# Sine range reduction of the filter network reworked across the vector and scalar engine programs

A Trainium2 kernel in raw Bass, reviewed for correctness before it was run.

## The reference

~~~python
import numpy as np
import jax
import jax.numpy as jnp
def _softmax(x, axis=-1):
    return jax.nn.softmax(x, axis=axis)
def _gelu(x):
    return jax.nn.gelu(x, approximate=True)
def _silu(x):
    return jax.nn.silu(x)
def _sigmoid(x):
    return jax.nn.sigmoid(x)
def _layernorm(x, axis=-1, eps=1e-05):
    m = jnp.mean(x, axis=axis, keepdims=True)
    v = jnp.var(x, axis=axis, keepdims=True)
    return (x - m) / jnp.sqrt(v + eps)
def _scatter_add(tgt, idx, src, axis=0):
    return tgt.at[idx].add(src)
def _segment_sum(src, seg, n):
    return jax.ops.segment_sum(src, seg, n)
kernel_name = 'mk_seq_postln_d1_jaxref_r4_62a1d0'
def setup_inputs(seed: int=0):
    np.random.seed(seed)
    _w = jnp.asarray
    def _L0_attn_setup():
        import jax, jax.numpy as jnp
        import numpy as np
        import math
        B = 2
        D_MODEL = 512
        L_MAX = 1024
        FILTER_ORDER = 64
        EMB_DIM = 3
        SHORT_K = 3
        def _pos_emb(L):
            t = jnp.linspace(0.0, 1.0, L)[:, None]
            t_resc = jnp.linspace(0.0, L - 1.0, L)
            w = 2.0 * math.pi * t_resc / L
            bands = (EMB_DIM - 1) // 2
            f = jnp.linspace(0.0001, bands - 1.0, bands)
            ang = f[None, :] * w[:, None]
            z = jnp.concatenate([t, jnp.cos(ang), -jnp.sin(ang)], axis=-1)
            return (z, t)
        def _filter_k(L, w0, b0, freq, w1, b1, w2, b2, w3):
            z, t = _pos_emb(L)
            h = jnp.sin(freq * (z @ w0.T + b0))
            h = jnp.sin(freq * (h @ w1.T + b1))
            h = jnp.sin(freq * (h @ w2.T + b2))
            h = h @ w3.T
            max_decay = math.log(0.01) / 0.3
            min_decay = math.log(0.01) / 1.5
            deltas = jnp.linspace(min_decay, max_decay, h.shape[-1])
            decay = jnp.exp(-t * jnp.abs(deltas)[None, :])
            return (h * decay).T
        def _fftconv(u, k, bias):
            L = u.shape[-1]
            n = 2 * L
            k_f = jnp.fft.rfft(k, n=n) / n
            u_f = jnp.fft.rfft(u, n=n)
            y = jnp.fft.irfft(u_f * k_f, n=n, norm='forward')[..., :L]
            return y + u * bias[:, None]
        key = jax.random.key(seed)
        ks = jax.random.split(key, 16)
        D = D_MODEL
        def n(k, shape, scale=0.02):
            return jax.random.normal(k, shape, dtype=jnp.float32) * scale
        return {'x': jax.random.normal(ks[0], (B, L_MAX, D), dtype=jnp.float32), 'in_proj_w': n(ks[1], (3 * D, D)), 'in_proj_b': n(ks[2], (3 * D,)), 'short_w': n(ks[3], (3 * D, 1, SHORT_K), 0.3), 'short_b': n(ks[4], (3 * D,), 0.1), 'mlp_w0': n(ks[5], (FILTER_ORDER, EMB_DIM), 0.5), 'mlp_b0': n(ks[6], (FILTER_ORDER,), 0.5), 'sin_freq': jnp.ones((1, FILTER_ORDER), dtype=jnp.float32), 'mlp_w1': n(ks[7], (FILTER_ORDER, FILTER_ORDER), 0.1), 'mlp_b1': n(ks[8], (FILTER_ORDER,), 0.1), 'mlp_w2': n(ks[9], (FILTER_ORDER, FILTER_ORDER), 0.1), 'mlp_b2': n(ks[10], (FILTER_ORDER,), 0.1), 'mlp_w3': n(ks[11], (D, FILTER_ORDER), 0.1), 'filter_bias': jax.random.normal(ks[12], (D,), dtype=jnp.float32), 'out_proj_w': n(ks[13], (D, D)), 'out_proj_b': n(ks[14], (D,))}
    _L0_attn_in = _L0_attn_setup()
    def _L0_ffn_setup():
        import jax, jax.numpy as jnp
        import numpy as np
        DIM = 512
        HID = 1408
        ZERO_POINT = 128.0
        def _qlinear(x, wq, scale):
            W = (wq.astype(jnp.float32) - ZERO_POINT) * scale[:, None]
            return jnp.einsum('bsd,hd->bsh', x, W)
        key = jax.random.key(seed)
        ks = jax.random.split(key, 7)
        B, S = (4, 512)
        sg = jax.random.uniform(ks[1], (HID,)) * (0.02 / np.sqrt(DIM)) + 0.0001
        su = jax.random.uniform(ks[3], (HID,)) * (0.02 / np.sqrt(DIM)) + 0.0001
        sd = jax.random.uniform(ks[5], (DIM,)) * (0.02 / np.sqrt(HID)) + 0.0001
        return {'x': jax.random.normal(ks[0], (B, S, DIM), dtype=jnp.float32), 'wq_gate': jax.random.randint(ks[2], (HID, DIM), 0, 64, dtype=jnp.int32), 's_gate': sg, 'wq_up': jax.random.randint(ks[4], (HID, DIM), 0, 64, dtype=jnp.int32), 's_up': su, 'wq_down': jax.random.randint(ks[6], (DIM, HID), 0, 64, dtype=jnp.int32), 's_down': sd}
    _L0_ffn_in = _L0_ffn_setup()
    _d = {'L0_attn_x': _L0_attn_in['x'], 'L0_attn_in_proj_w': _L0_attn_in['in_proj_w'], 'L0_attn_in_proj_b': _L0_attn_in['in_proj_b'], 'L0_attn_short_w': _L0_attn_in['short_w'], 'L0_attn_short_b': _L0_attn_in['short_b'], 'L0_attn_mlp_w0': _L0_attn_in['mlp_w0'], 'L0_attn_mlp_b0': _L0_attn_in['mlp_b0'], 'L0_attn_sin_freq': _L0_attn_in['sin_freq'], 'L0_attn_mlp_w1': _L0_attn_in['mlp_w1'], 'L0_attn_mlp_b1': _L0_attn_in['mlp_b1'], 'L0_attn_mlp_w2': _L0_attn_in['mlp_w2'], 'L0_attn_mlp_b2': _L0_attn_in['mlp_b2'], 'L0_attn_mlp_w3': _L0_attn_in['mlp_w3'], 'L0_attn_filter_bias': _L0_attn_in['filter_bias'], 'L0_attn_out_proj_w': _L0_attn_in['out_proj_w'], 'L0_attn_out_proj_b': _L0_attn_in['out_proj_b'], 'L0_ffn_wq_gate': _L0_ffn_in['wq_gate'], 'L0_ffn_s_gate': _L0_ffn_in['s_gate'], 'L0_ffn_wq_up': _L0_ffn_in['wq_up'], 'L0_ffn_s_up': _L0_ffn_in['s_up'], 'L0_ffn_wq_down': _L0_ffn_in['wq_down'], 'L0_ffn_s_down': _L0_ffn_in['s_down']}
    _x0 = _d['L0_attn_x']
    _d['L0_attn_x'] = jax.random.normal(jax.random.fold_in(jax.random.key(seed), 1), (8, 512, 512), dtype=_x0.dtype)
    del _x0
    return _d
def reference(L0_attn_x, L0_attn_in_proj_w, L0_attn_in_proj_b, L0_attn_short_w, L0_attn_short_b, L0_attn_mlp_w0, L0_attn_mlp_b0, L0_attn_sin_freq, L0_attn_mlp_w1, L0_attn_mlp_b1, L0_attn_mlp_w2, L0_attn_mlp_b2, L0_attn_mlp_w3, L0_attn_filter_bias, L0_attn_out_proj_w, L0_attn_out_proj_b, L0_ffn_wq_gate, L0_ffn_s_gate, L0_ffn_wq_up, L0_ffn_s_up, L0_ffn_wq_down, L0_ffn_s_down):
    def _L0_attn_ref(x, in_proj_w, in_proj_b, short_w, short_b, mlp_w0, mlp_b0, sin_freq, mlp_w1, mlp_b1, mlp_w2, mlp_b2, mlp_w3, filter_bias, out_proj_w, out_proj_b):
        import jax, jax.numpy as jnp
        import numpy as np
        import math
        B = 2
        D_MODEL = 512
        L_MAX = 1024
        FILTER_ORDER = 64
        EMB_DIM = 3
        SHORT_K = 3
        def _pos_emb(L):
            t = jnp.linspace(0.0, 1.0, L)[:, None]
            t_resc = jnp.linspace(0.0, L - 1.0, L)
            w = 2.0 * math.pi * t_resc / L
            bands = (EMB_DIM - 1) // 2
            f = jnp.linspace(0.0001, bands - 1.0, bands)
            ang = f[None, :] * w[:, None]
            z = jnp.concatenate([t, jnp.cos(ang), -jnp.sin(ang)], axis=-1)
            return (z, t)
        def _filter_k(L, w0, b0, freq, w1, b1, w2, b2, w3):
            z, t = _pos_emb(L)
            h = jnp.sin(freq * (z @ w0.T + b0))
            h = jnp.sin(freq * (h @ w1.T + b1))
            h = jnp.sin(freq * (h @ w2.T + b2))
            h = h @ w3.T
            max_decay = math.log(0.01) / 0.3
            min_decay = math.log(0.01) / 1.5
            deltas = jnp.linspace(min_decay, max_decay, h.shape[-1])
            decay = jnp.exp(-t * jnp.abs(deltas)[None, :])
            return (h * decay).T
        def _fftconv(u, k, bias):
            L = u.shape[-1]
            n = 2 * L
            k_f = jnp.fft.rfft(k, n=n) / n
            u_f = jnp.fft.rfft(u, n=n)
            y = jnp.fft.irfft(u_f * k_f, n=n, norm='forward')[..., :L]
            return y + u * bias[:, None]
        Bn, L, D = x.shape
        u = x @ in_proj_w.T + in_proj_b
        u = jnp.transpose(u, (0, 2, 1))
        uc = jax.lax.conv_general_dilated(u, short_w, window_strides=(1,), padding=[(SHORT_K - 1, SHORT_K - 1)], feature_group_count=3 * D, dimension_numbers=('NCH', 'OIH', 'NCH'))
        uc = uc[..., :L] + short_b[None, :, None]
        x0, x1, v = jnp.split(uc, 3, axis=1)
        k = _filter_k(L, mlp_w0, mlp_b0, sin_freq, mlp_w1, mlp_b1, mlp_w2, mlp_b2, mlp_w3)
        v = v * x1
        v = _fftconv(v, k, filter_bias)
        y = v * x0
        y = jnp.transpose(y, (0, 2, 1))
        return y @ out_proj_w.T + out_proj_b
    def _L0_ffn_ref(x, wq_gate, s_gate, wq_up, s_up, wq_down, s_down):
        import jax, jax.numpy as jnp
        import numpy as np
        DIM = 512
        HID = 1408
        ZERO_POINT = 128.0
        def _qlinear(x, wq, scale):
            W = (wq.astype(jnp.float32) - ZERO_POINT) * scale[:, None]
            return jnp.einsum('bsd,hd->bsh', x, W)
        gate = _qlinear(x, wq_gate, s_gate)
        gate = jax.nn.silu(gate)
        up = _qlinear(x, wq_up, s_up)
        return _qlinear(gate * up, wq_down, s_down)
    x = L0_attn_x
    x = _layernorm(x + _L0_attn_ref(x, L0_attn_in_proj_w, L0_attn_in_proj_b, L0_attn_short_w, L0_attn_short_b, L0_attn_mlp_w0, L0_attn_mlp_b0, L0_attn_sin_freq, L0_attn_mlp_w1, L0_attn_mlp_b1, L0_attn_mlp_w2, L0_attn_mlp_b2, L0_attn_mlp_w3, L0_attn_filter_bias, L0_attn_out_proj_w, L0_attn_out_proj_b), axis=-1)
    x = _layernorm(x + _L0_ffn_ref(x, L0_ffn_wq_gate, L0_ffn_s_gate, L0_ffn_wq_up, L0_ffn_s_up, L0_ffn_wq_down, L0_ffn_s_down), axis=-1)
    return x
_drawn_inputs = setup_inputs
def setup_inputs(seed=0):
    import zlib
    import numpy as np
    out = dict(_drawn_inputs(seed))
    spreads = {'L0_attn_sin_freq': (1.0, 0.6)}
    factors = {'L0_attn_in_proj_b': 8.0,
     'L0_attn_mlp_w0': 2.982,
     'L0_attn_mlp_b1': 8.0,
     'L0_attn_mlp_b2': 8.0,
     'L0_attn_filter_bias': 6.667,
     'L0_attn_out_proj_b': 3.006,
     'L0_ffn_s_gate': 5.956,
     'L0_ffn_s_up': 6.626,
     'L0_ffn_s_down': 3.072}
    for name, (base, spread) in spreads.items():
        noise = np.random.default_rng([zlib.crc32(name.encode()), seed]).standard_normal(out[name].shape)
        drawn = base * np.exp(spread * noise) if base else spread * noise
        out[name] = jnp.asarray(drawn.astype(out[name].dtype))
    for name, factor in factors.items():
        out[name] = (out[name] * factor).astype(out[name].dtype)
    return out
~~~

## The kernel before

This version passed the check below.

Parts that the change does not touch are left out, as marked.

~~~python
from contextlib import ExitStack
import concourse.bass as bass
from concourse import mybir
P = 128
NSEQ, L, D = 8, 512, 512
HID = 1408
TB = L // P
CB = D // P
HB = HID // P
TAPS = 3
ORDER = 64
HALVES = 2 * NSEQ
W = 2 * P
EPS = 1e-5
ZERO_POINT = 128.0
V, X1, X0 = 0, 1, 2
COLS = {V: 2, X1: 1, X0: 0}
MAGIC = 12582912.0
TWO_PI = 6.283185307179586
TWO_PI_HI = 6.28125
PI_BELOW = 3.1415925
LN1, LN2 = 0, 1
F32 = mybir.dt.float32
F32R = mybir.dt.float32r
F16 = mybir.dt.float16
BF16 = mybir.dt.bfloat16
I32 = mybir.dt.int32
ALU = mybir.AluOpType
ACT = mybir.ActivationFunctionType
NFLOAT, NCODE, CODE_SLOTS, TEMPS = 17, 35, 5, 4
def unit(n, beat):
    m, q = (n - 4, HB - 2 + beat) if beat < 2 else (n - 3, beat - 2)
    return (m, q) if 0 <= m < HALVES else None
def before(m, q):
    return (m, q - 1) if q else (m - 1, HB - 1)
PAIRS_OF_BEAT = [[(0, 0)], [(0, 1), (0, 2)], [(0, 3)], [(1, 1)], [(1, 2)], [(1, 3)], [(2, 2)], [(2, 3)], [(3, 3)], [], []]
PROJECTION_OF_BEAT = {1: (0, V), 2: (0, X1), 3: (1, V), 4: (1, X1), 5: (0, X0), 6: (1, X0)}
INVERSE_OF_BEAT = {2: 0, 5: 1, 8: 2}
SPECTRUM_OF_BEAT = {0: (0, 1), 3: (2,), 6: (3,)}
LAST = HALVES - 1
BY_DMA = range(1, HALVES - 3)
BY_SQUARES = range(2, NSEQ)
SQUARE = 32
def shared(n, beat):
    ips, out, steps = n < HALVES, 0 <= n - 2 < HALVES, []
    if beat == 0 and 0 <= n - 3 < HALVES and n - 3 not in BY_DMA:
        steps += [("x2t", n - 3, 0), ("x2t", n - 3, 1)]
    if beat in (6, 7) and out:
        steps += [("op", n - 2, beat - 6)]
    if beat in PROJECTION_OF_BEAT and ips:
        steps += [("ip", n, *PROJECTION_OF_BEAT[beat])]
    if beat in (7, 8) and ips and n not in (1, 2):
        steps += [("tv", n, beat - 7)]
# ... lines 54 to 57 left out
    if beat in INVERSE_OF_BEAT and 1 <= n <= HALVES:
        steps += [("iv", n - 1, INVERSE_OF_BEAT[beat])]
    if beat in (9, 10) and n % 2 == 1 and n + 1 < HALVES and (n + 1) // 2 not in BY_SQUARES:
        steps += [("xt", (n + 1) // 2, 2 * (beat - 9) + b) for b in range(2)]
    return steps
READER = {"ip": "conv", "iv": "y", "op": "ln1", "tv": "vsplit", "xt": "xsplit", "x2t": "x2split"}
# ... lines 64 to 70 left out
def beat_steps(n, beat):
    convs, out, ffn = 1 <= n <= HALVES, 0 <= n - 2 < HALVES, 0 <= n - 3 < HALVES
    done = 0 <= n - 4 < HALVES
    u = unit(n, beat)
    steps = []
# ... lines 76 to 100 left out
    steps += [("z", *at) for kind, *at in earlier if kind == "iv"]
    if beat == 3 and done:
        steps += [("ln2", n - 4, 0), ("x2add", n - 4, 0)]
    if beat == 3 and done and n >= HALVES:
# ... lines 105 to 154 left out
STAGE_OF_BEAT = {0: (2, 3), 1: (4, 5, 6), 2: (7, 8), 3: (9, 10), 4: (11, 12), 5: (13, 14), 6: (15, ), 7: (16, )}
SPEC_OF_BEAT = {(0, 6): 0, (0, 7): 1, (0, 8): 2, (1, 0): 3}
# ... lines 157 to 167 left out
FILLING = {
# ... lines 169 to 216 left out
EMPTYING = {
# ... lines 218 to 241 left out
def program():
    steps = [("warm", 0, 8), ("xt", 0, 0), ("xt", 0, 1), ("xsplit", 0, 0), ("xsplit", 0, 1), ("stage", 0), ("xt", 0, 2),
             ("xt", 0, 3), ("xsplit", 0, 2), ("xsplit", 0, 3), ("stage", 1), ("net", 0), ("arg", 0), ("bias", ),
             ("warm", 1, 6)]
    for n in range(HALVES + 4):
# ... lines 247 to 253 left out
def build(nc, x, win, wout, wg, wu, wd, fwd, shifted, inv, decay, z_pos, w0, w1, w2, w3, net_cols, fbias,
          conv_w, conv_cols, gate_cols, up_cols, down_row, out_row, identity, out):
    ctx = ExitStack()
    with ctx:
        def sb(name, shape, dt):
            return ctx.enter_context(nc.sbuf_tensor(name, shape, dt))
        def sem(name):
            return ctx.enter_context(nc.semaphore(name))
# ... lines 262 to 279 left out
        gate_scale, up_scale = (sb(f"{n}_scale", [P, HB], F32) for n in ("gate", "up"))
        net = sb("net", [P, 4], F32)
        minus_half = sb("minus_half", [P, 2], F32)
        xstage = sb("xstage", [P, TB, D], F32)
        turned = sb("turned", [P, L], F32)
        xT_hi, xT_lo = (sb(f"xT_{n}", [P, CB, L], F32R) for n in ("hi", "lo"))
        cv = sb("cv", [P, 2, L], F32)
        cx1 = sb("cx1", [P, L], F32)
        cx0 = sb("cx0", [P, CB, L], F32)
        vT_hi, vT_lo = (sb(f"vT_{n}", [P, TB, W], F32R) for n in ("hi", "lo"))
        acc = sb("acc", [P, TB, 2, W], F32)
        tmp = sb("tmp", [P, TEMPS, 2, W], F32)
        za_hi, za_lo = (sb(f"za_{n}", [P, 2, L], F32R) for n in ("hi", "lo"))
        zb_hi, zb_lo = (sb(f"zb_{n}", [P, 2, 2, P], F32R) for n in ("hi", "lo"))
        x2 = sb("x2", [P, TB, D], F32)
        x2T_hi, x2T_lo = (sb(f"x2T_{n}", [P, CB, L], F16) for n in ("hi", "lo"))
        hid = sb("hid", [P, 2, W], F32)
        parts = sb("parts", [P, 2, 2, D], F16)
        hid_hi, hid_lo = (sb(f"hid_{n}", [P, 2, W], F32R) for n in ("hi", "lo"))
        stats = sb("stats", [P, 2, 2, 6], F32)
        moments = sb("moments", [P, 2, 2, 2], F32)
        var_eps, rstd, shift = (sb(n, [P, 2, 2], F32) for n in ("var_eps", "rstd", "shift"))
        gate_up = [ctx.enter_context(nc.psum_tensor(f"gate_up{n}", [P, 2, W], F32)) for n in range(2)]
        down = [ctx.enter_context(nc.psum_tensor(f"down{n}", [P, D], F32)) for n in range(2)]
        spectrum = [ctx.enter_context(nc.psum_tensor(f"spectrum{n}", [P, 2, W], F32)) for n in range(2)]
        bank = [ctx.enter_context(nc.psum_tensor(f"bank{n}", [P, D], F32)) for n in range(2)]
        wd_scratch = nc.dram_tensor("wd_scratch", (HID, D), F32).ap()
        ident_in, consts_in, taps_in, late_in, decay_in = (sem(f"{n}_in") for n in ("ident", "consts", "taps", "late", "decay"))
        w3_in, inv_in, parts_set, zeros_set, w_in = (sem(n) for n in ("w3_in", "inv_in", "parts_set", "zeros_set", "w_in"))
        staged = [sem(f"staged{n}") for n in range(4)]
        code_in = [sem(f"code_in{n}") for n in range(CODE_SLOTS)]
        wd_saved = [sem(f"wd_saved{n}") for n in range(CODE_SLOTS)]
        wd_in = [sem(f"wd_in{n}") for n in range(3)]
        x_in = [sem(f"x_in{n}") for n in range(TB)]
        res_in = [sem(f"res_in{n}") for n in range(TB)]
        stored = [sem(f"stored{n}") for n in range(TB)]
        stage_hi, stage_used, code_done = sem("stage_hi"), sem("stage_used"), sem("code_done")
        bias_step, half_set, table_set = sem("bias_step"), sem("half_set"), sem("table_set")
        net_mm, net_step, net_sin = sem("net_mm"), sem("net_step"), sem("net_sin")
        k_mm, k_done, filt_mm, filt_done = sem("k_mm"), sem("k_done"), sem("filt_mm"), sem("filt_done")
        bank_ready, spectrum_ready = sem("bank_ready"), sem("spectrum_ready")
        gate_up_ready, down_done = sem("gate_up_ready"), sem("down_done")
        bank_read, made_done = [sem(f"bank_read{n}") for n in range(4)], sem("made_done")
        temp_added = sem("temp_added")
        x_hi_done, x_lo_done, x_turned = sem("x_hi_done"), sem("x_lo_done"), sem("x_turned")
        tap2_done, tap1_done, v1_done = sem("tap2_done"), sem("tap1_done"), sem("v1_done")
        v_hi_done, z_hi_done, z_lo_done = sem("v_hi_done"), sem("z_hi_done"), sem("z_lo_done")
        res_biased, x2_hi_done, x2_lo_done = sem("res_biased"), sem("x2_hi_done"), sem("x2_lo_done")
        x2t_in = sem("x2t_in")
        half_down, tail_added, tail_normed = sem("half_down"), sem("tail_added"), sem("tail_normed")
        silu_done, h_done, h_hi_done, h_lo_done = sem("silu_done"), sem("h_done"), sem("h_hi_done"), sem("h_lo_done")
        ln_stat, ln_mean, ln_var, ln_rstd, ln_shift, ln_done = (
            [sem(f"ln{w}_{n}") for w in (1, 2)] for n in ("stat", "mean", "var", "rstd", "shift", "done"))
        def f32(ap):
            return ap.bitcast(F32)
        def flat(ap):
            return ap.rearrange("p a b -> p (a b)")
        def rows(kb):
            return slice(kb * P, (kb + 1) * P)
        floats = []
        for h in range(2):
            for t in (V, X1, X0):
                for c in range(2):
                    at0 = COLS[t] * D + h * W + c * P
                    cs = slice(at0, at0 + P)
                    src = win[:, cs].rearrange("(a p) c -> p a c", p=P)
                    floats.append((src, win_hi[:, :, cs], win_lo[:, :, cs]))
            if h == 0:
                floats.append((fwd, fwd_hi[:, :], fwd_lo[:, :]))
        for kb in range(CB):
            floats.append((wout[rows(kb), :], wout_hi[:, kb, :], wout_lo[:, kb, :]))
        def float_slot(k):
            src, hi, _ = floats[k]
# ... lines 353 to 356 left out
        for a in range(0, HID, D):
            b = min(a + D, HID)
            for src, dst in ((wg, wg_sb), (wu, wu_sb)):
                for kb in range(CB):
                    codes.append((src[rows(kb), a:b], b - a, dst[:, kb, a:b]))
            for j in range(a // P, b // P):
                down_code[j] = len(codes)
                codes.append((wd[rows(j), :], D, None))
        code_slots = [flat(x2T_lo[:, 0:2, :].bitcast(F32)), flat(x2T_lo[:, 2:4, :].bitcast(F32)),
                      flat(x2T_hi[:, 2:4, :].bitcast(F32)), flat(hid[:, :, :]), flat(x2T_hi[:, 0:2, :].bitcast(F32))]
        saves_before = [[sum(codes[c][2] is None for c in range(n, k, CODE_SLOTS)) for k in range(NCODE + 1)]
                        for n in range(CODE_SLOTS)]
        assert len(floats) == NFLOAT and len(codes) == NCODE
# ... lines 370 to 373 left out
        filter_k = acc[:, :, :, :].rearrange("p d r c -> p d (r c)")
        arg = tmp[:, 0, 0, :].rearrange("p (a b) -> p a b", a=2)
        turns = tmp[:, 1, 0, :].rearrange("p (a b) -> p a b", a=2)
        def half_of(k):
            return slice(k * ORDER, (k + 1) * ORDER)
# ... lines 379 to 384 left out
        def last_use(index, k):
            return max((n for n in range(k) if bank_index[n] == index), default=None)
        def read_of(k):
            return bank_read[bank_index[k]], bank_index[:k + 1].count(bank_index[k])
        def row_tile(m, b):
            return (xstage if m >= HALVES - 2 else x2)[:, pair_block(m, b), :]
        def temp_of(step):
            return tmp[:, temp[step] % TEMPS, :, :]
        def z_of(n, i):
            if n % 2 == 0:
                return za_hi[:, :, rows(i)], za_lo[:, :, rows(i)]
            return zb_hi[:, i % 2, :, :], zb_lo[:, i % 2, :, :]
        def by_squares(s):
            return min(max(s - BY_SQUARES[0], 0), len(BY_SQUARES))
        def x_blocks(s):
            return TB * by_squares(s) + s - by_squares(s)
        def turned_block(kb):
            return xstage[:, kb - 1, :] if kb else turned[:, :]
        def by_dma(m):
# ... lines 404 to 408 left out
        def _(sp):
            def load_x(s, tb):
                if s - 1 in BY_SQUARES:
                    sp.wait_ge(x_lo_done, TB * by_squares(s - 1) + min(tb + 2, TB))
                elif s:
                    sp.wait_ge(bank_ready, use["xt", s - 1, tb] + 1)
                if s in BY_SQUARES:
                    for a in range(P // SQUARE):
                        at0 = tb * P + a * SQUARE
                        src = x[s * L:(s + 1) * L, at0:at0 + SQUARE].rearrange("(b j) i -> j b i", j=SQUARE)
                        dst = xstage[a * SQUARE:(a + 1) * SQUARE, tb, :].rearrange("j (b i) -> j b i", i=SQUARE)
                        sp.dma_start(dst, src).then_inc(x_in[tb], 16)
                else:
                    row = (s * TB + tb) * P
                    sp.dma_start(xstage[:, tb, :], x[row:row + P, :]).then_inc(x_in[tb], 16)
            def load_float(k):
                if k >= 4:
# ... lines 426 to 477 left out
            for kind, *at in steps:
                if kind == "xload":
                    load_x(*at)
                elif kind == "code":
                    k, = at
                    if codes[k][2] is None:
                        save_down(k)
                    if k and k - 1 + CODE_SLOTS < NCODE:
# ... lines 486 to 492 left out
                elif kind == "x2dma":
# ... lines 494 to 498 left out
                    if m >= 2:
                        sp.wait_ge(gate_up_ready, HB * (m - 1))
                    for part, dst, done in ((0, x2T_hi, x2_hi_done), (1, x2T_lo, x2_lo_done)):
                        for b in range(2):
                            sp.wait_ge(done, 2 * (m if part == 0 else by_dma(m)) + b + 1)
                            sp.dma_start_transpose(dst[:, :, rows(pair_block(m, b))], parts[:, b, part, :]).then_inc(x2t_in, 16)
                elif kind == "store":
# ... lines 506 to 513 left out
                elif kind == "resload":
                    m, b = at
                    tb = pair_block(m, b)
                    row = (m // 2 * TB + tb) * P
                    if m >= HALVES - 2:
                        sp.wait_ge(x_lo_done, TB * by_squares(NSEQ))
                        sp.dma_start(xstage[:, tb, :], x[row:row + P, :]).then_inc(x_in[tb], 16)
                        continue
                    if m >= 2:
                        sp.wait_ge(stored[tb], 16 * (m // 2))
                    else:
                        sp.wait_ge(stage_used, NFLOAT)
                    sp.dma_start(x2[:, tb, :], x[row:row + P, :]).then_inc(res_in[tb], 16)
            for tb in range(TB):
                sp.wait_ge(stored[tb], 16 * NSEQ)
        @block.scalar
        def _(act):
            A = nc.scalar.activation
            act.dma_start(down_scale[:3, :], z_pos).then_inc(consts_in, 16)
            act.wait_ge(zeros_set, 1)
            for k in range(2):
                act.dma_start(first_w[:, k, half_of(k)], w0).then_inc(consts_in, 16)
            for k in range(2):
                act.dma_start(net[half_of(k), :], net_cols).then_inc(consts_in, 16)
            for layer, w in ((1, w1), (2, w2)):
                for k in range(2):
                    act.dma_start(small_w[half_of(k), layer - 1, half_of(k)], w).then_inc(w_in, 16)
            act.wait_ge(half_set, 1)
            A(shift[:, 0, :], minus_half[:, :], ACT.Sin).then_inc(table_set, 1)
            for kind, *at in steps:
                if kind == "stage":
                    k, = at
                    act.wait_ge(staged[k % 4], 16 * (k // 4) + 16)
                    A(floats[k][1], float_slot(k), ACT.Copy).then_inc(stage_hi, 1)
                elif kind == "sin":
                    layer, = at
                    act.wait_ge(net_step, 6 * (layer + 1))
                    A(arg, arg, ACT.Sin).then_inc(net_sin, 1)
                elif kind == "spec":
                    d, r = at
                    act.wait_ge(filt_mm, 2 * d + r + 1)
                    A(filt[:, d, r, :], filter_banks[(2 * d + r) % 2], ACT.Copy).then_inc(filt_done, 1)
                elif kind == "code":
                    k, = at
                    _, cols, dst = codes[k]
                    slot = code_slots[k % CODE_SLOTS][:, :cols]
                    act.wait_ge(code_in[k % CODE_SLOTS], 16 * (k // CODE_SLOTS) + 16)
                    A(slot if dst is None else dst, slot.bitcast(I32), ACT.Copy, bias=-ZERO_POINT).then_inc(code_done, 1)
                elif kind == "xsplit":
                    s, tb = at
                    if s in BY_SQUARES:
                        act.wait_ge(x_turned, TB * by_squares(s) + tb + 1)
                        act.wait_ge(bank_ready, use["ip", 2 * s - 1, 1, X0] + 1)
                        A(xT_hi[:, tb, :], turned_block(tb), ACT.Copy).then_inc(x_hi_done, 1)
                    else:
                        k = use["xt", s, tb]
                        act.wait_ge(bank_ready, k + 1)
                        src = bank_of(k).rearrange("p (c t) -> p c t", c=CB)
                        A(xT_hi[:, :, rows(tb)], src, ACT.Copy).then_inc(x_hi_done, 1)
                elif kind == "conv":
                    n, c, t = at
                    q = COLS[t] * CB + 2 * (n % 2) + c
                    k = use["ip", n, c, t]
                    act.wait_ge(bank_ready, k + 1)
                    if t == V and n > 0:
                        act.wait_ge(bank_ready, use["tv", n - 1, 1] + 1)
                    elif t == X1:
                        act.wait_ge(v1_done, 2 * n + c)
                    elif t == X0 and n == 1:
                        act.wait_ge(filt_mm, 2 * TB)
                    elif t == X0 and n >= 2:
# ... lines 585 to 588 left out
                    for a, b in ((0, 1), (1, 2), (2, L)):
                        last = A(dst[:, a:b], bank_of(k)[:, a:b], ACT.Identity, scale=taps[:, q, 2:3],
                                 bias=conv_bias[:, min(a, 2), q:q + 1])
                    last.then_inc(tap2_done, 1)
                elif kind == "vsplit":
# ... lines 594 to 610 left out
                elif kind == "norm":
                    w, m = at
                    act.wait_ge(ln_shift[w], m + 1)
                    for b in range(1 if (w, m) == (LN2, LAST) else 2):
                        A(row_tile(m, b), row_tile(m, b), ACT.Identity, scale=rstd[:, w, b:b + 1],
                          bias=shift[:, w, b:b + 1]).then_inc(ln_done[w], 1)
                elif kind == "x2split":
# ... lines 618 to 633 left out
                elif kind == "silu":
# ... lines 635 to 640 left out
                    if k >= 2:
                        act.wait_ge(h_lo_done, k - 1)
                    A(hid[:, k % 2, :], gate_up[k % 2][:, 0, :], ACT.Silu, scale=gate_scale[:, q:q + 1]).then_inc(silu_done, 1)
                elif kind == "hhi":
                    m, q = at
# ... lines 646 to 651 left out
        def _(pool):
            G = nc.gpsimd
            G.memset(minus_half[:, :], -0.5).then_inc(half_set, 1)
            for kind, *at in steps:
                if kind == "stage":
                    k, = at
                    pool.wait_ge(stage_hi, k + 1)
                    _, hi, lo = floats[k]
                    G.tensor_tensor(lo, float_slot(k), f32(hi), ALU.subtract).then_inc(stage_used, 1)
                elif kind == "v1":
                    n, c = at
                    for which in (V, X1):
                        pool.wait_ge(*read_of(use["ip", n, c, which]))
                    G.tensor_tensor(cv[:, c, :], cv[:, c, :], cx1[:, :], ALU.mult).then_inc(v1_done, 1)
                elif kind == "acc":
                    n, j, i, part = at
                    first, second = ("mul", n, j, i, 0), ("mul", n, j, i, 1)
                    if part == 0 and j:
                        pool.wait_ge(made_done, made[first] + 1)
                        pool.wait_ge(temp_added, temp["mul", n, j - 1, i, 1] + 1)
                        G.tensor_tensor(acc[:, i, :, :], acc[:, i, :, :], temp_of(first), ALU.add).then_inc(temp_added, 1)
                    elif part:
                        pool.wait_ge(made_done, made[second] + 1)
                        if j:
                            pool.wait_ge(temp_added, temp[first] + 1)
                        t = temp_of(second)
                        G.tensor_tensor(acc[:, i, 0, :], acc[:, i, 0, :], t[:, 1, :], ALU.subtract)
                        G.tensor_tensor(acc[:, i, 1, :], acc[:, i, 1, :], t[:, 0, :], ALU.add).then_inc(temp_added, 1)
                elif kind == "z":
                    n, i = at
                    h = n % 2
                    hi, lo = z_of(n, i)
                    pool.wait_ge(z_hi_done, TB * n + i + 1)
                    G.tensor_tensor(lo, cx0[:, 2 * h:2 * h + 2, rows(i)], f32(hi), ALU.subtract).then_inc(z_lo_done, 1)
                elif kind == "resid":
                    m, b = at
                    tb = pair_block(m, b)
                    if m >= HALVES - 2:
                        pool.wait_ge(x_in[tb], 16 * x_blocks(NSEQ) + 16)
                    else:
                        pool.wait_ge(res_in[tb], 16 * (m // 2 + 1))
                    if m == 0:
                        pool.wait_ge(late_in, 64)
                    G.tensor_tensor(row_tile(m, b), row_tile(m, b), out_bias[:, :], ALU.add).then_inc(res_biased, 1)
                elif kind == "x2add" and tuple(at) != (LAST, 1):
                    m, b = at
                    pool.wait_ge(made_done, made["ln2", m, b] + 1)
                    G.tensor_tensor(row_tile(m, b), row_tile(m, b), flat(temp_of(("ln2", m, b))), ALU.add).then_inc(temp_added, 1)
                elif kind == "var":
                    w, m = at
                    pool.wait_ge(ln_var[w], m + 1)
                    pool.wait_ge(ln_done[w], 2 * m)
                    G.tensor_tensor(rstd[:, w, :], var_eps[:, w, :], minus_half[:, :], ALU.pow).then_inc(ln_rstd[w], 1)
        @block.vector
        def _(dve):
            Vv = nc.vector
            TT, STT, TS = Vv.tensor_tensor, Vv.scalar_tensor_tensor, Vv.tensor_scalar
            Vv.memset(parts[:, 0, 0, :], 0.0).then_inc(parts_set, 1)
            Vv.memset(flat(hid[:, :, :]), 0.0).then_inc(zeros_set, 1)
            for kind, *at in steps:
                if kind == "bias":
                    dve.wait_ge(taps_in, 32)
                    done = 0
                    for row, tap, base in ((0, 2, in_out_bias[:, 1, :]), (1, 1, conv_bias[:, 0, :]), (2, 0, conv_bias[:, 1, :])):
                        TT(conv_bias[:, row, :], in_out_bias[:, 0, :], taps[:, :, tap], ALU.mult).then_inc(bias_step, 1)
                        dve.wait_ge(bias_step, done + 1)
                        TT(conv_bias[:, row, :], conv_bias[:, row, :], base, ALU.add).then_inc(bias_step, 1)
                        dve.wait_ge(bias_step, done + 2)
                        done += 2
                elif kind == "arg":
                    layer, = at
                    step = 6 * layer
                    if layer == 0:
                        dve.wait_ge(consts_in, 80)
                    dve.wait_ge(net_mm, layer + 1)
                    src = filter_banks[0][:, :W].rearrange("p (a b) -> p a b", a=2)
                    TS(arg, src, net[:, layer:layer + 1], net[:, 3:4], ALU.add, ALU.mult).then_inc(net_step, 1)
                    dve.wait_ge(net_step, step + 1)
                    TS(turns, arg, 1.0 / TWO_PI, MAGIC, ALU.mult, ALU.add).then_inc(net_step, 1)
                    dve.wait_ge(net_step, step + 2)
                    TS(turns, turns, -MAGIC, None, ALU.add).then_inc(net_step, 1)
                    dve.wait_ge(net_step, step + 3)
                    STT(out=arg, in0=turns, scalar=-TWO_PI_HI, in1=arg, op0=ALU.mult, op1=ALU.add).then_inc(net_step, 1)
                    dve.wait_ge(net_step, step + 4)
                    STT(out=arg, in0=turns, scalar=TWO_PI_HI - TWO_PI, in1=arg, op0=ALU.mult, op1=ALU.add).then_inc(net_step, 1)
                    dve.wait_ge(net_step, step + 5)
                    TS(arg, arg, PI_BELOW, -PI_BELOW, ALU.min, ALU.max).then_inc(net_step, 1)
                elif kind == "xturn":
                    s, kb = at
                    dve.wait_ge(x_in[kb], 16 * x_blocks(s + 1))
                    done = TB * by_squares(s) + kb
                    if kb:
                        dve.wait_ge(x_turned, done)
                    elif s > BY_SQUARES[0]:
                        dve.wait_ge(x_lo_done, done - TB + 1)
                    Vv.transpose(turned_block(kb), xstage[:, kb, :]).then_inc(x_turned, 1)
                elif kind == "kmm":
                    d, = at
                    dve.wait_ge(k_mm, d + 1)
                    if d == 0:
                        dve.wait_ge(decay_in, 16 * (TB + 3))
                    TT(filter_k[:, d, :], filter_banks[d], filter_k[:, d, :], ALU.mult).then_inc(k_done, 1)
                    if d == TB - 1:
                        dve.wait_ge(k_done, 1)
                        TT(filter_k[:1, 0, :], filter_k[:1, 0, :], flat(tmp[:1, 2, :, :]), ALU.add).then_inc(k_done, 1)
                elif kind == "xsplit":
                    s, tb = at
                    dve.wait_ge(x_hi_done, TB * s + tb + 1)
                    if s in BY_SQUARES:
                        TT(xT_lo[:, tb, :], turned_block(tb), f32(xT_hi[:, tb, :]), ALU.subtract).then_inc(x_lo_done, 1)
                        continue
                    k = use["xt", s, tb]
                    src = bank_of(k).rearrange("p (c t) -> p c t", c=CB)
                    TT(xT_lo[:, :, rows(tb)], src, f32(xT_hi[:, :, rows(tb)]), ALU.subtract).then_inc(bank_read[bank_index[k]], 1)
                elif kind == "conv":
                    n, c, t = at
                    q = COLS[t] * CB + 2 * (n % 2) + c
                    k = use["ip", n, c, t]
                    number = convs["conv", n, c, t]
                    src = bank_of(k)
                    dst = (cv[:, c, :], cx1[:, :], cx0[:, 2 * (n % 2) + c, :])[t]
                    dve.wait_ge(tap2_done, number + 1)
                    STT(out=dst[:, 1:], in0=src[:, :L - 1], scalar=taps[:, q, 1:2], in1=dst[:, 1:],
                        op0=ALU.mult, op1=ALU.add).then_inc(tap1_done, 1)
                    dve.wait_ge(tap1_done, number + 1)
                    STT(out=dst[:, 2:], in0=src[:, :L - 2], scalar=taps[:, q, 0:1], in1=dst[:, 2:],
                        op0=ALU.mult, op1=ALU.add).then_inc(bank_read[bank_index[k]], 1)
                elif kind == "vsplit":
                    n, jp = at
                    k = use["tv", n, jp]
                    dve.wait_ge(v_hi_done, 2 * n + jp + 1)
                    TT(flat(vT_lo[:, 2 * jp:2 * jp + 2, :]), bank_of(k), f32(flat(vT_hi[:, 2 * jp:2 * jp + 2, :])),
                       ALU.subtract).then_inc(bank_read[bank_index[k]], 1)
                elif kind == "mul":
                    n, j, i, part = at
                    h = n % 2
                    dve.wait_ge(spectrum_ready, TB * n + j + 1)
                    if n == 0 and part == 0 and j == 0:
                        dve.wait_ge(filt_done, 2 * min(i + 2, TB))
                    step = ("mul", *at)
                    if step not in temp:
                        if n:
                            dve.wait_ge(bank_ready, use["iv", n - 1, i] + 1)
                        dst = acc[:, i, :, :]
                    else:
                        if temp[step] >= TEMPS:
                            dve.wait_ge(temp_added, temp[step] - TEMPS + 1)
                        dst = temp_of(step)
                    k_part = filt[:, i - j, part:part + 1, h * W:(h + 1) * W].to_broadcast([P, 2, W])
                    TT(dst, spectrum[j % 2][:, :, :], k_part, ALU.mult).then_inc(made_done, 1)
                elif kind == "y":
                    n, i = at
# ... lines 804 to 808 left out
                    sums = bank_of(k)[:, :W].rearrange("p (c t) -> p c t", c=2)
                    TT(y, sums, y, ALU.mult).then_inc(bank_read[bank_index[k]], 1)
                elif kind == "ln1":
                    m, b = at
                    k = use["op", m, b]
                    dve.wait_ge(bank_ready, k + 1)
                    dve.wait_ge(res_biased, 2 * m + b + 1)
                    TT(row_tile(m, b), bank_of(k), row_tile(m, b), ALU.add).then_inc(bank_read[bank_index[k]], 1)
                elif kind == "ln2":
                    m, b = at
# ... lines 819 to 822 left out
                    if m == 0:
                        dve.wait_ge(late_in, 64)
                    step = ("ln2", m, b)
                    dve.wait_ge(temp_added, temp[step] - TEMPS + 1)
                    TT(flat(temp_of(step)), down[b][:, :], down_scale[:, :], ALU.mult).then_inc(made_done, 1)
                elif kind == "x2add" and tuple(at) == (LAST, 1):
                    m, b = at
                    dve.wait_ge(made_done, made["ln2", m, b] + 1)
                    TT(row_tile(m, b), row_tile(m, b), flat(temp_of(("ln2", m, b))), ALU.add).then_inc(tail_added, 1)
                elif kind == "stat":
                    w, m, b = at
# ... lines 834 to 837 left out
                    else:
                        dve.wait_ge(temp_added, temp["ln2", m, b] + 1)
                    Vv.bn_stats(stats[:, w, b, :], row_tile(m, b)).then_inc(ln_stat[w], 1)
                elif kind == "var":
                    w, m = at
                    for b in range(2):
                        dve.wait_ge(ln_stat[w], 2 * m + b + 1)
                        Vv.bn_aggr(moments[:, w, b, :], stats[:, w, b, :]).then_inc(ln_mean[w], 1)
                    dve.wait_ge(ln_mean[w], 2 * m + 2)
                    TS(var_eps[:, w, :], moments[:, w, :, 1], EPS, None, ALU.add).then_inc(ln_var[w], 1)
                elif kind == "norm":
                    w, m = at
                    dve.wait_ge(ln_rstd[w], m + 1)
                    STT(out=shift[:, w, :], in0=moments[:, w, :, 0], scalar=-1.0, in1=rstd[:, w, :],
                        op0=ALU.mult, op1=ALU.mult).then_inc(ln_shift[w], 1)
                    if (w, m) == (LN2, LAST):
                        dve.wait_ge(ln_shift[w], m + 1)
                        TS(row_tile(m, 1), row_tile(m, 1), rstd[:, w, 1:2], shift[:, w, 1:2], ALU.mult, ALU.add)\
                            .then_inc(tail_normed, 1)
                elif kind == "x2split":
# ... lines 858 to 865 left out
                    ts = rows(pair_block(m, b))
                    TT(x2T_lo[:, :, ts], src, x2T_hi[:, :, ts], ALU.subtract).then_inc(bank_read[bank_index[k]], 1)
                elif kind == "x2part":
                    m, b = at
                    dve.wait_ge(x2_hi_done, 2 * m + b + 1)
                    TT(parts[:, b, 1, :], row_tile(m, b), parts[:, b, 0, :], ALU.subtract).then_inc(x2_lo_done, 1)
                elif kind == "hmul":
                    m, q = at
# ... lines 874 to 877 left out
                    STT(out=hid[:, k % 2, :], in0=gate_up[k % 2][:, 1, :], scalar=up_scale[:, q:q + 1], in1=hid[:, k % 2, :],
                        op0=ALU.mult, op1=ALU.mult).then_inc(h_done, 1)
                elif kind == "hlo":
                    m, q = at
                    k = HB * m + q
                    dve.wait_ge(h_hi_done, k + 1)
                    TT(hid_lo[:, k % 2, :], hid[:, k % 2, :], f32(hid_hi[:, k % 2, :]), ALU.subtract).then_inc(h_lo_done, 1)
        @block.tensor
        def _(pe):
# ... lines 887 to 899 left out
            for kind, *at in steps:
# ... lines 901 to 908 left out
                elif kind == "net":
# ... lines 910 to 915 left out
                    else:
                        pe.wait_ge(net_sin, layer)
                        pe.wait_ge(w_in, 64)
                        last = mm(filter_banks[0][:, :W], small_w[:, layer - 1, :], flat(arg), start=True, stop=True)
                    last.then_inc(net_mm, 1)
                elif kind == "kmm":
                    d, = at
                    if d == 0:
                        pe.wait_ge(net_sin, 3)
                        pe.wait_ge(w3_in, 32)
                    mm(filter_banks[d], arg[half_of(d // 2), d % 2, :], out_bias[half_of(d // 2), :], start=True, stop=True).then_inc(k_mm, 1)
                elif kind == "spec":
                    d, r = at
# ... lines 929 to 938 left out
                elif kind == "ip":
# ... lines 940 to 944 left out
                    if n % 2 == 0 and (c, t) == (0, V):
                        if n // 2 in BY_SQUARES:
                            pe.wait_ge(x_lo_done, TB * by_squares(n // 2) + TB)
                        else:
                            pe.wait_ge(*read_of(use["xt", n // 2, TB - 1]))
                    at0 = COLS[t] * D + (2 * (n % 2) + c) * P
                    cs = slice(at0, at0 + P)
                    three(dst[:, :], [(win_hi[:, kb, cs], win_lo[:, kb, cs], xT_hi[:, kb, :], xT_lo[:, kb, :])
                                      for kb in range(CB)]).then_inc(bank_ready, 1)
                elif kind == "xt":
                    s, tb = at
                    k = use["xt", s, tb]
                    dst = free_bank(k)
                    pe.wait_ge(x_in[tb], 16 * x_blocks(s + 1))
                    if s == 0 and tb == 0:
                        pe.wait_ge(ident_in, 16)
# ... lines 961 to 1086 left out
ORDER_OF_ARGUMENTS = ["x", "win", "wout", "wg", "wu", "wd", "fwd", "shifted", "inv", "decay", "z_pos", "w0", "w1", "w2",
                      "w3", "net_cols", "fbias", "conv_w", "conv_cols", "gate_cols", "up_cols", "down_row", "out_row",
                      "identity"]
def kernel(**inputs):
# ... lines 1091 to 1095 left out
    args = [nc.dram_tensor(f"in_{n}", arrays[n].shape, _mybir.dt.from_np(arrays[n].dtype), kind="ExternalInput").ap()
            for n in ORDER_OF_ARGUMENTS]
    out = nc.dram_tensor("out", (NSEQ * L, D), _mybir.dt.float32, kind="ExternalOutput").ap()
# ... lines 1099 to 1102 left out
~~~

## The change

The change shortens the range reduction that precedes each of the three sine layers of the filter network. The frequency column is divided by 2π once, so the argument comes out in turns. One fused instruction adds and subtracts `MAGIC` to round it to whole turns, one subtraction leaves a fraction within half a turn, and the scalar engine's `scale=-2 * PI_BELOW` brings it back to radians. This takes each layer from six vector instructions to three, plus a single extra one for the frequency.

~~~diff
--- before.py
+++ after.py
@@ -16,9 +16,8 @@
 V, X1, X0 = 0, 1, 2
 COLS = {V: 2, X1: 1, X0: 0}
 MAGIC = 12582912.0
 TWO_PI = 6.283185307179586
-TWO_PI_HI = 6.28125
 PI_BELOW = 3.1415925
 LN1, LN2 = 0, 1
 F32 = mybir.dt.float32
 F32R = mybir.dt.float32r
@@ -315,8 +314,9 @@
         stored = [sem(f"stored{n}") for n in range(TB)]
         stage_hi, stage_used, code_done = sem("stage_hi"), sem("stage_used"), sem("code_done")
         bias_step, half_set, table_set = sem("bias_step"), sem("half_set"), sem("table_set")
         net_mm, net_step, net_sin = sem("net_mm"), sem("net_step"), sem("net_sin")
+        freq_set, turn_set = sem("freq_set"), sem("turn_set")
         k_mm, k_done, filt_mm, filt_done = sem("k_mm"), sem("k_done"), sem("filt_mm"), sem("filt_done")
         bank_ready, spectrum_ready = sem("bank_ready"), sem("spectrum_ready")
         gate_up_ready, down_done = sem("gate_up_ready"), sem("down_done")
         bank_read, made_done = [sem(f"bank_read{n}") for n in range(4)], sem("made_done")
@@ -546,10 +546,10 @@
                     act.wait_ge(staged[k % 4], 16 * (k // 4) + 16)
                     A(floats[k][1], float_slot(k), ACT.Copy).then_inc(stage_hi, 1)
                 elif kind == "sin":
                     layer, = at
-                    act.wait_ge(net_step, 6 * (layer + 1))
-                    A(arg, arg, ACT.Sin).then_inc(net_sin, 1)
+                    act.wait_ge(net_step, 2 * (layer + 1))
+                    A(arg, arg, ACT.Sin, scale=-2 * PI_BELOW).then_inc(net_sin, 1)
                 elif kind == "spec":
                     d, r = at
                     act.wait_ge(filt_mm, 2 * d + r + 1)
                     A(filt[:, d, r, :], filter_banks[(2 * d + r) % 2], ACT.Copy).then_inc(filt_done, 1)
@@ -719,33 +719,20 @@
                         dve.wait_ge(bias_step, done + 2)
                         done += 2
                 elif kind == "arg":
                     layer, = at
-                    step = 6 * layer
+                    step = 2 * layer
                     if layer == 0:
                         dve.wait_ge(consts_in, 80)
+                        TS(net[:, 3:4], net[:, 3:4], 1.0 / TWO_PI, None, ALU.mult).then_inc(freq_set, 1)
+                        dve.wait_ge(freq_set, 1)
                     dve.wait_ge(net_mm, layer + 1)
                     src = filter_banks[0][:, :W].rearrange("p (a b) -> p a b", a=2)
                     TS(arg, src, net[:, layer:layer + 1], net[:, 3:4], ALU.add, ALU.mult).then_inc(net_step, 1)
                     dve.wait_ge(net_step, step + 1)
-                    TS(turns, arg, 1.0 / TWO_PI, MAGIC, ALU.mult, ALU.add).then_inc(net_step, 1)
-                    dve.wait_ge(net_step, step + 2)
-                    TS(turns, turns, -MAGIC, None, ALU.add).then_inc(net_step, 1)
-                    dve.wait_ge(net_step, step + 3)
-                    STT(out=arg, in0=turns, scalar=-TWO_PI_HI, in1=arg, op0=ALU.mult, op1=ALU.add).then_inc(net_step, 1)
-                    dve.wait_ge(net_step, step + 4)
-                    STT(out=arg, in0=turns, scalar=TWO_PI_HI - TWO_PI, in1=arg, op0=ALU.mult, op1=ALU.add).then_inc(net_step, 1)
-                    dve.wait_ge(net_step, step + 5)
-                    TS(arg, arg, PI_BELOW, -PI_BELOW, ALU.min, ALU.max).then_inc(net_step, 1)
-                elif kind == "xturn":
-                    s, kb = at
-                    dve.wait_ge(x_in[kb], 16 * x_blocks(s + 1))
-                    done = TB * by_squares(s) + kb
-                    if kb:
-                        dve.wait_ge(x_turned, done)
-                    elif s > BY_SQUARES[0]:
-                        dve.wait_ge(x_lo_done, done - TB + 1)
-                    Vv.transpose(turned_block(kb), xstage[:, kb, :]).then_inc(x_turned, 1)
+                    TS(turns, arg, MAGIC, -MAGIC, ALU.add, ALU.add).then_inc(turn_set, 1)
+                    dve.wait_ge(turn_set, layer + 1)
+                    TT(arg, turns, arg, ALU.subtract).then_inc(net_step, 1)
                 elif kind == "kmm":
                     d, = at
                     dve.wait_ge(k_mm, d + 1)
                     if d == 0:
~~~

## The check

The check is the build for the chip, then a run in the instruction-level simulator with its race detector on. The run must end, and the outputs must be finite and agree with the reference within bounds. The ways it can end:

A. it passes
B. a data race: two accesses to the same memory (SBUF, PSUM or DRAM) that nothing orders, a PSUM bank conflict among them
C. a semaphore race: a wait that different increments can meet, or an increment or clear that is not ordered with a wait and can change what the wait sees
D. deadlock or hang: instructions wait on each other for ever, whether the build finds the cycle, the simulator stops, or the run times out
E. NaN or inf turns up in an output or on the way
F. wrong values: finite, but they differ from the reference by more than the check allows
G. a read of memory that was never written or still holds another tile's data, or an access out of bounds
H. the build refuses the kernel: no space, an operand or instruction that the hardware rules do not allow, or a check of the builder such as low-precision accumulation
I. the chip stops the program with an error

## The review, before the run

**Removed handler (highest risk).** The last hunk does more than rewrite `arg`. It also deletes the whole branch `elif kind == "xturn":` from the vector program, and no added line puts it back. The hunk header `-719,33 +719,20` agrees with that count: after `TT(arg, turns, arg, ALU.subtract)` the next branch is `kmm`.

The deleted branch held `Vv.transpose(turned_block(kb), xstage[:, kb, :]).then_inc(x_turned, 1)`. That is the only visible increment of `x_turned`. The other engines' programs show none, and the vector lines left out lie inside other named branches.

The wait on it remains. In the scalar `xsplit` branch, for `s in BY_SQUARES`, the code runs `act.wait_ge(x_turned, TB * by_squares(s) + tb + 1)`. `BY_SQUARES` is `range(2, 8)`, so the first such step is s = 2, tb = 0. There `by_squares(2)` is 0, so the wait asks for 1 while the semaphore stays at 0.

No other route supplies these sequences. `shared` emits the PE `xt` transposes only for `(n + 1) // 2 not in BY_SQUARES`, which leaves s = 1, and `program` adds s = 0. The dispatch is an if/elif chain, and the vector chain shows no final `else`. A leftover `xturn` step is therefore skipped in silence, with no build error from Python.

Consequences at s = 2:
- The scalar engine stops in order, so `x_hi_done` stops at 8.
- The vector `xsplit` waits for `x_hi_done` at `TB * 2 + 0 + 1` = 9 and stops.
- PE's `ip` for n = 4 waits for `x_lo_done` ≥ 4 and stops.
- SP's `load_x(3, ...)` waits for `x_lo_done` ≥ 2 and stops.
- The final `stored` waits are never met.

**Sine semaphores.** `net_step` now gets two increments per layer, from the first `TS` and from the `TT`. The vector wait is `step + 1` with `step = 2 * layer`, and the scalar wait is `2 * (layer + 1)`, so the counts match over three layers. `turn_set` gets one per layer and is awaited at `layer + 1`. `freq_set` gets one in total and is awaited at 1. Each semaphore has a single incrementing engine. Safe.

**Buffers.** `net[:, 3:4]` is rewritten in place after `consts_in` reaches 80, which is five DMAs of 16. Its read follows `freq_set`, and the update sits under `layer == 0`, so it is applied once. `turns` is rewritten one layer later, behind the chain `net_step` → Sin → `net_sin` → matmul → `net_mm`. `arg` is written by `TT` in place, element for element, before the `Sin`. Safe.

**Operands.** `TT(arg, turns, arg, ...)` takes two SBUF inputs of the same shape starting at the same partition. The frequency and bias columns stay fp32 pointer scalars. Safe.

**Numerics.** `turns - arg` lies within ±0.5, and `-2 * PI_BELOW` maps it to ±3.1415925, so the clamp is not missed. The sign is right: −2π(turns − arg) = 2π(arg − turns). The scale differs from 2π by about 5e-8 relative. Fusing `MAGIC, -MAGIC` depends on fp32 rounding between the two operations. The Trainium skill's page on the Vector engine gives its compute as fp32, which supports this. If the rounding failed, the filter would be wrong, but that would show only at the comparison.

**Other readers of `net_step`.** The shown programs have none beyond those updated. Any stale wait on the old total of 18 in lines left out would also be a hang.

**Order of failures.** The filter network runs before the first `xsplit` step of s = 2 and should finish. Nothing in it looks like a race, an uninitialised read or a refused operand. The first failure is then the unmet `x_turned` wait, before any comparison of outputs.

The place that deserves the least trust is the scalar wait on `x_turned`, whose producer is gone.

Chances: A 1%, B 1%, C 1%, D 94%, E 0.5%, F 1%, G 0.5%, H 0.5%, I 0.5%.

Forecast: D

## The result

The version deadlocked.

~~~text
DeadlockException: Deadlock detected!
simulate(): machine quiescent with 7 timeline(s) still parked — deadlock:
  core 0 I-1286: parked on SemWait { wait: SyncWait { sync_type: semaphore, id: 166, ant_name: Some("x_turned"), wait_mode: sem_ge_imm, wait_value: Some(1), wait_reg: None }, receive_overhead_ns: 4 }
  core 0 I-254: parked on SemWait { wait: SyncWait { sync_type: semaphore, id: 157, ant_name: Some("down_done"), wait_mode: sem_ge_imm, wait_value: Some(7), wait_reg: None }, receive_overhead_ns: 0 }
  core 0 I-3407: parked on SemWait { wait: SyncWait { sync_type: semaphore, id: 162, ant_name: Some("made_done"), wait_mode: sem_ge_imm, wait_value: Some(59), wait_reg: None }, receive_overhead_ns: 8 }
  core 0 I-4941: parked on SemWait { wait: SyncWait { sync_type: semaphore, id: 164, ant_name: Some("x_hi_done"), wait_mode: sem_ge_imm, wait_value: Some(9), wait_reg: None }, receive_overhead_ns: 7 }
  core 0 I-4943: parked on DeviceAcquire { device: Engine { engine: DVE, component: WAIT_STAGE }, role: OTHER, parts: DeviceParts { mask: 65535, mode: 0 } }
  core 0 I-4945: parked on DeviceAcquire { device: Engine { engine: DVE, component: WAIT_STAGE }, role: OTHER, parts: DeviceParts { mask: 65535, mode: 0 } }
  core 0 I-8461: parked on SemWait { wait: SyncWait { sync_type: semaphore, id: 183, ant_name: Some("h_lo_done"), wait_mode: sem_ge_imm, wait_value: Some(7), wait_reg: None }, receive_overhead_ns: 12 }
  Core 0: ACT is stuck at I-1286 (EventSemaphore, just before kernel.py:567): x_turned (Sem166) is 0 and must be >= 1. Nothing found on this core adds to it.
  Core 0: SP is stuck at I-254 (DMACopy, kernel.py:449): down_done (Sem157) is 6 and must be >= 7. PE I-8465 (Matmult, kernel.py:1035) would add 1, but comes 4 instructions after I-8461, where PE is stuck; 169 more instructions would add to it.
  Core 0: PE is stuck at I-8461 (EventSemaphore, just before kernel.py:1034): h_lo_done (Sem183) is 6 and must be >= 7. DVE I-4956 (TensorTensor, kernel.py:871) would add 1, but comes 9 instructions after I-4941, where DVE is stuck; 169 more instructions would add to it.
  Core 0: DVE is stuck at I-4941 (TensorTensor, kernel.py:748): x_hi_done (Sem164) is 8 and must be >= 9. ACT I-1287 (Activation, kernel.py:567) would add 1, but comes 1 instruction after I-1286, where ACT is stuck; 23 more instructions would add to it.
[cut]
~~~

## The repair

A later version passed the same check. Against the failing version:

~~~diff
--- before.py
+++ after.py
@@ -723,21 +723,30 @@
                     step = 2 * layer
                     if layer == 0:
                         dve.wait_ge(consts_in, 80)
                         TS(net[:, 3:4], net[:, 3:4], 1.0 / TWO_PI, None, ALU.mult).then_inc(freq_set, 1)
                         dve.wait_ge(freq_set, 1)
                     dve.wait_ge(net_mm, layer + 1)
                     src = filter_banks[0][:, :W].rearrange("p (a b) -> p a b", a=2)
                     TS(arg, src, net[:, layer:layer + 1], net[:, 3:4], ALU.add, ALU.mult).then_inc(net_step, 1)
                     dve.wait_ge(net_step, step + 1)
-                    TS(turns, arg, MAGIC, -MAGIC, ALU.add, ALU.add).then_inc(turn_set, 1)
+                    TS(turns, arg, MAGIC, None, ALU.add).then_inc(turn_set, 1)
                     dve.wait_ge(turn_set, layer + 1)
-                    TT(arg, turns, arg, ALU.subtract).then_inc(net_step, 1)
+                    STT(out=arg, in0=turns, scalar=-MAGIC, in1=arg, op0=ALU.add, op1=ALU.subtract).then_inc(net_step, 1)
+                elif kind == "xturn":
+                    s, kb = at
+                    dve.wait_ge(x_in[kb], 16 * x_blocks(s + 1))
+                    done = TB * by_squares(s) + kb
+                    if kb:
+                        dve.wait_ge(x_turned, done)
+                    elif s > BY_SQUARES[0]:
+                        dve.wait_ge(x_lo_done, done - TB + 1)
+                    Vv.transpose(turned_block(kb), xstage[:, kb, :]).then_inc(x_turned, 1)
                 elif kind == "kmm":
                     d, = at
                     dve.wait_ge(k_mm, d + 1)
                     if d == 0:
                         dve.wait_ge(decay_in, 16 * (TB + 3))
                     TT(filter_k[:, d, :], filter_banks[d], filter_k[:, d, :], ALU.mult).then_inc(k_done, 1)
                     if d == TB - 1:
                         dve.wait_ge(k_done, 1)
                         TT(filter_k[:1, 0, :], filter_k[:1, 0, :], flat(tmp[:1, 2, :, :]), ALU.add).then_inc(k_done, 1)
~~~

## Why

The cause is the deleted branch `elif kind == "xturn":` in the vector program. It held `Vv.transpose(turned_block(kb), xstage[:, kb, :]).then_inc(x_turned, 1)`, the only increment of `x_turned` in the printed code. The vector chain has no final `else`, so a step it does not name is skipped without an error. The tool confirms the missing producer: "Nothing found on this core adds to it."

The waiter was left in place. The scalar `xsplit` branch, which stands before the vector program in the file, still runs `act.wait_ge(x_turned, TB * by_squares(s) + tb + 1)` for `s in BY_SQUARES`. The first such sequence is s = 2. With tb = 0 the target is 4 * 0 + 0 + 1 = 1, which is the value in the message.

The other stalls follow, engine by engine:

- **ACT.** I-1286 is the wait on `x_turned`. I-1287, the next instruction, would raise `x_hi_done`. ACT stands at I-1286, so I-1287 never runs. Sequences 0 and 1 gave `x_hi_done` 2 * 4 = 8.
- **DVE.** I-4941 waits for `TB * s + tb + 1` = 4 * 2 + 0 + 1 = 9, so DVE waits for ACT's I-1287. I-4943 and I-4945 are parked waiting to acquire the wait stage of the same engine. I-4956, which would raise `h_lo_done`, comes after I-4941.
- **PE.** I-8461 waits for `h_lo_done` ≥ 7, so PE waits for DVE's I-4956. I-8465, which would raise `down_done`, comes after I-8461.
- **SP.** I-254 waits for `down_done` ≥ 7, so SP waits for PE's I-8465.

I-3407 waits on `made_done`, which the vector program raises in the printed code. The printed part of the message does not name its engine. Pool is the one left by elimination.

This is not a cycle. It is a chain that ends at a semaphore with no producer. The remaining counts fit too: `x_hi_done` lacks 1 + 23 = 24 increments, which is 6 sequences of `BY_SQUARES` times 4 blocks.

The sine semaphores did not stop the run. PE waits for `net_sin` at 3 before the filter product, and it had gone far past that point, into work of the feed-forward part.

The lines of the repair that remove the fault are the restored `xturn` branch. Its text is the same as the deleted branch. It brings back the transposes into `turned_block(kb)` as well as the increments, so it cures the fault rather than silencing the check. Without the transposes, `xT_hi` would be copied from blocks that were never turned.

The other two changed lines have nothing to do with the deadlock. `TS(turns, arg, MAGIC, None, ALU.add)` and the `STT` with `scalar=-MAGIC` leave `turn_set` at one increment per layer and `net_step` at two. They store the sum with `MAGIC` in the fp32 tile `turns` before `MAGIC` is taken away again. The rounding to whole turns then no longer depends on what happens between two operations of one instruction.

The evidence does not settle whether the fused `MAGIC, -MAGIC` form gives right values in this simulator. The failing run never reached a comparison, and the repair changed both places at once. Restoring the branch alone is the smallest repair for the deadlock (not run).

## On a chip

It would hang on a chip as well: the scalar engine would wait on a semaphore that no instruction raises, and the other engines would stop behind it. This rests on the code and on the Trainium skill's page on debugging hangs, which lists unsatisfiable semaphore waits among the causes of hangs at kernel level; no run on a chip is shown.

## The review in hindsight

The review was right. The deciding step was to read the last hunk for what it removed as well as what it added: "It also deletes the whole branch `elif kind == "xturn":`". It then searched the other programs for another producer of `x_turned` and worked out the first unmet wait as 1 at s = 2, tb = 0. It also predicted the vector stop, `x_hi_done` at 8 against 9.

Two of its consequences were off. It wrote that "PE's `ip` for n = 4 waits for `x_lo_done` ≥ 4 and stops" and that SP stops in `load_x(3, ...)`. PE stopped earlier, on `h_lo_done` ≥ 7, and SP on `down_done` ≥ 7. For PE and SP the review followed only the waits on `x_lo_done`. An in-order vector engine stopped at `xsplit` also withholds every later increment in its stream, such as the one in `hlo`. The lines that hold those two waits are left out above, so their exact place could not be read; the forecast did not depend on it.

Its doubt about rounding between `MAGIC` and `-MAGIC` remains open, since no run shown compared outputs with that form in place.

## What to carry to other kernels

When a change rewrites one branch of a dispatch chain, compare the branch names before and after: a step whose handler is gone is skipped in silence if the chain has no final `else`. For every `then_inc` a change removes, check whether the remaining waits on that semaphore can still be met, and whether the work they waited for is still done. In a deadlock report, start from the wait that nothing adds to; the other engines may be stopped on unrelated semaphores only because an in-order engine ahead of them has stopped.
